# A change to a kernel

A Trainium2 kernel in Tile. Each change is traced through the code before it is run; then its result is given, and at the end why.

## The inputs

From the reference program:

~~~python
kernel_name = 'mk_conv_preact_d2_conv_nhwc128_bc8a62'
~~~

The reference program's inputs, by name, type and shape:

~~~text
x: float32 [1, 256, 256, 128]
L0_conv_kv_x: float32 [1, 256, 256, 128]
L0_conv_bias1: float32 [1, 1, 4, 256, 256]
L0_conv_bias2: float32 [1, 256, 1, 1, 256]
L0_conv_wq: float32 [128, 128]
L0_conv_wk: float32 [128, 128]
L0_conv_wv: float32 [128, 128]
L0_conv_wg: float32 [128, 128]
L0_conv_bg: float32 [128]
L0_conv_wo: float32 [128, 128]
L0_conv_bo: float32 [128]
L1_conv_norm1_w: float32 [1]
L1_conv_norm1_b: float32 [1]
L1_conv_kqv_wr: float32 [3, 1, 8, 16, 8]
L1_conv_kqv_wi: float32 [3, 1, 8, 16, 8]
L1_conv_kqv_bias: float32 [3, 8]
L1_conv_kqv_sw: float32 [3, 8, 1]
L1_conv_kqv_sb: float32 [3, 8]
L1_conv_p_wr: float32 [8, 1, 32, 16]
L1_conv_p_wi: float32 [8, 1, 32, 16]
L1_conv_p_bias: float32 [1]
L1_conv_p_sw: float32 [1, 8]
L1_conv_p_sb: float32 [1]
L1_conv_attn_norm_w: float32 [1]
L1_conv_attn_norm_b: float32 [1]
L1_conv_norm2_w: float32 [4]
L1_conv_norm2_b: float32 [4]
L1_conv_mix_wr: float32 [2, 4, 4, 32, 16]
L1_conv_mix_wi: float32 [2, 4, 4, 32, 16]
L1_conv_mix_bias: float32 [2, 4]
L1_conv_mix_sw: float32 [2, 4, 4]
L1_conv_mix_sb: float32 [2, 4]
L1_conv_mon_w: float32 [4]
L1_conv_mon_b: float32 [4]
~~~

## The kernel

This version passes the check below. Parts that the changes do not touch are left out, as marked.

~~~python
import math
from contextlib import ExitStack
import numpy as np
import concourse.bass as bass
import concourse.tile as tile
from concourse import mybir
from concourse.masks import make_identity
FP = mybir.dt.float32
AF = mybir.ActivationFunctionType
ALU = mybir.AluOpType
AX = mybir.AxisListType
ENG = mybir.EngineType
PSUM = bass.MemoryType.PSUM
DRAM = bass.MemoryType.DRAM
P = 128
# ... lines 16 to 32 left out
def group_stats(nc, pool, psum, mv, gavg, tag):
    mr = pool.tile([P, 2], FP, tag=tag + "_mr", name=tag + "_mr")
    ps = psum.tile([P, 512], FP, tag="a", name=tag + "_ps")
    nc.tensor.matmul(ps[:, 0:1], gavg, mv[:, 0:1], start=True, stop=True)
    nc.scalar.copy(mr[:, 0:1], ps[:, 0:1])
# ... lines 38 to 44 left out
    nc.scalar.copy(gv, ps2[:, 0:1])
# ... lines 46 to 68 left out
        ps = psum.tile([P, 512], FP, tag="a", name=tag + "_ps")
# ... lines 70 to 80 left out
def layer0(tc, I, C, ident, x1d, U, Q2, mv2, groups):
# ... lines 82 to 84 left out
    with ExitStack() as ctx:
# ... lines 86 to 94 left out
        rows = Rows(tc, I, rctx, x1d, U, Q2, mv2, wT, bg, adft, bad, ident)
        steps = rows.run()
        next(steps)
        with tc.tile_pool(name="l0p", bufs=2) as pp, tc.tile_pool(
            name="l0pp", bufs=4, space=PSUM
        ) as ps_p:
# ... lines 101 to 107 left out
            for b in range(NB):
                xb = room[:, 2048 * (1 + b % 5) : 2048 * (2 + b % 5)].rearrange("p (n c) -> p n c", c=P)
                nc.sync.dma_start(xb, xr[b])
                for t in range(4):
                    ps = ps_p.tile([P, 512], FP, tag="a", name=f"xps_{b}_{t}")
                    for k in range(4):
                        nc.tensor.transpose(ps[:, k * P : (k + 1) * P], xb[:, 4 * t + k, :], ident)
                    nc.vector.bn_stats(stats[:, b * 4 + t, :], ps)
                if b == 2:
# ... lines 117 to 119 left out
                    for n in ("wq", "wk", "wv", "wg", "wo"):
# ... lines 121 to 123 left out
                        nc.tensor.transpose(ps[:, 0:P], w, ident)
# ... lines 125 to 127 left out
                        else:
                            nc.scalar.copy(wT[n], ps[:, 0:P])
                    for k, share in ((1, late / NB), (0, 1 - late / NB)):
                        nc.gpsimd.tensor_scalar(gavg[:, k], gavg[:, 0], share, None, ALU.mult)
                if b == 8:
                    rows.prepare(pp, ps_p)
# ... lines 134 to 150 left out
            rows.load(0)
            rows.load(1)
            last = pp.tile([P, 2], FP, name="mv1", bufs=1)
            with tc.manual_schedule(engines={ENG.PE, ENG.Activation, ENG.DVE, ENG.Pool}):
# ... lines 155 to 170 left out
                rows.fold(ps, mr, "wq")
                next(steps)
                rows.fold(ps, mr, "wg")
# ... lines 174 to 176 left out
        with tc.tile_pool(name="l0f", bufs=1) as fp, tc.tile_pool(
            name="l0fp", bufs=1, space=PSUM
        ) as ps_f, tc.tile_pool(name="l0fg", bufs=1, space=PSUM) as ps_g:
# ... lines 180 to 194 left out
            with tc.If(again > 0):
                layer0_general(tc, I, ident, x1d, U, Q2, wT, mr, bg, adft)
# ... lines 197 to 199 left out
def row_sums(nc, U, Q2, mv2, k):
    t = slice(32 * k, 32 * k + 32)
    nc.vector.tensor_reduce(mv2[:, k, 0:1], U[:, 0, t], AX.X, ALU.add)
    nc.vector.tensor_reduce(mv2[:, k, 1:2], Q2[:, t], AX.X, ALU.add)
class Rows:
    def __init__(self, tc, I, ctx, x1d, U, Q2, mv2, wT, bg, adft, bad, ident):
        self.tc, self.I, self.ctx, self.x1d, self.U, self.Q2 = tc, I, ctx, x1d, U, Q2
        self.wT, self.bg, self.adft = wT, bg, adft
        self.bad, self.ident, self.mv2 = bad, ident, mv2
# ... lines 209 to 220 left out
        self.rows, self.raw = {}, {}
# ... lines 222 to 231 left out
    def prepare(self, bp, ps_b):
        nc, I, ident = self.tc.nc, self.I, self.ident
# ... lines 234 to 239 left out
        for h in range(4):
            ps = ps_b.tile([P, 512], FP, tag="a", name=f"b1ps_{h}")
            for c in range(2):
                for j in range(2):
                    nc.tensor.transpose(
                        ps[:, (2 * c + j) * P : (2 * c + j + 1) * P], b1n[:, h, j, c * P : (c + 1) * P], ident
# ... lines 246 to 249 left out
        ps = ps_b.tile([P, 512], FP, tag="a", name="b2ps")
        for c in range(2):
            for j in range(2):
                nc.tensor.transpose(
                    ps[:, (2 * c + j) * P : (2 * c + j + 1) * P], b2n[:, j, c * P : (c + 1) * P], ident
                )
        nc.scalar.copy(self.b2T.rearrange("p c s -> p (c s)"), ps)
    def load(self, g):
        nc = self.tc.nc
        t = self.ld.tile([P, 2, 16, 32], FP, tag="xk", name=f"xk_{g}")
        for k, src in enumerate((self.x, self.kv)):
            pieces = src[2 * g : 2 * g + 2].rearrange("s (b t) c -> t (s b) c", t=32)
            for a in range(4):
                ch = slice(32 * a, 32 * a + 32)
                nc.sync.dma_start(t[ch, k], pieces[:, :, ch])
        self.raw[g] = t
    def run(self):
        tc, NS = self.tc, self.NS
        nc = tc.nc
        ctx, wT, rows, raw = self.ctx, self.wT, self.rows, self.raw
        b1T, b2T, bad = self.b1T, self.b2T, self.bad
        first = ctx.enter_context(tc.tile_pool(name="l0w1", bufs=2))
        ps_a = ctx.enter_context(tc.tile_pool(name="l0a", bufs=4, space=PSUM))
        pairs = {}
        turned = first.tile([P, 6, 512], FP, name="turned", bufs=1)
        def by_columns(out, w, src, start=True, stop=True):
            for h in range(4):
                hd = slice(32 * h, 32 * h + 32)
                nc.tensor.matmul(out[hd], w[:, hd], src, start=start, stop=stop)
        def row(s):
            return pairs[s // 2], slice(256 * (s % 2), 256 * (s % 2) + 256)
# ... lines 281 to 289 left out
        def keys(s):
            p, q = row(s)
            ps = ps_a.tile([P, 512], FP, tag="a", name=f"qk_{s}")
            rows[s] = {"qk": ps}
            by_columns(ps[:, 256:512], wT["wk"], p["kvT"][:, q])
        def project(s):
            p, q = row(s)
            if s not in rows:
                keys(s)
            r = rows[s]
            ps = r.pop("qk")
            by_columns(ps[:, 0:256], self.wn["wq"], p["xT"][:, q])
            r["qkT"] = first.tile([P, 512], FP, tag="qkT", name=f"qkT_{s}")
            nc.scalar.activation(r["qkT"], ps, AF.Identity, bias=self.qb)
        def values(g):
# ... lines 305 to 308 left out
            p["v"] = first.tile([P, 4, P], FP, tag="v", name=f"v_{g}")
            nc.scalar.copy(p["v"].rearrange("p c d -> p (c d)"), ps)
# ... lines 311 to 318 left out
        def scores(s):
            r = rows[s]
            qkT = r["qkT"]
            sc = [ps_s.tile([P, 2, 512], FP, tag=f"s{hp}", name=f"sc_{s}_{hp}") for hp in range(2)]
            for c in range(2):
                for h in range(4):
                    p = slice(32 * h, 32 * h + 32)
# ... lines 326 to 340 left out
        def weigh(s):
            r = rows[s]
            for hp, sc in enumerate(r.pop("sc")):
# ... lines 344 to 355 left out
        def attend(s):
            r = rows.pop(s)
            p, q = row(s)
            ps = ps_a.tile([P, 512], FP, tag="a", name=f"av_{s}")
            for c in range(2):
                for h in range(4):
                    hd = slice(32 * h, 32 * h + 32)
# ... lines 363 to 383 left out
        def store(g):
# ... lines 385 to 387 left out
            for a in range(4):
                ch = slice(32 * a, 32 * a + 32)
                nc.sync.dma_start(pieces[:, :, ch], t[ch])
        def back(g, ps, rows=(0, 1)):
# ... lines 392 to 394 left out
            for s in rows:
                for k in (2 * s, 2 * s + 1):
                    nc.tensor.transpose(ps[:, k * P : (k + 1) * P], p["xT"][:, k * P : (k + 1) * P], self.ident)
                nc.scalar.copy(
# ... lines 399 to 415 left out
        def spectrum(g):
# ... lines 417 to 423 left out
            nc.scalar.copy(
# ... lines 425 to 436 left out
        with tc.manual_schedule(engines={ENG.PE, ENG.Activation, ENG.DVE, ENG.Pool, ENG.SP}):
            values(0)
            turn(1)
            for i in range(0, NS + 1):
# ... lines 441 to 450 left out
                if 0 <= i < NS:
                    exp = rows[i].pop("exp")
# ... lines 453 to 499 left out
def layer0_general(tc, I, ident, x1d, U, Q2, wT, mr, bg, adft):
# ... lines 501 to 503 left out
    with ExitStack() as ctx:
# ... lines 505 to 514 left out
        with tc.For_i(0, NS, 1) as s:
# ... lines 516 to 523 left out
            for j in range(2):
                nc.tensor.transpose(ps[:, j * P : (j + 1) * P], xt[:, j, :], ident)
                nc.tensor.transpose(ps[:, 256 + j * P : 256 + (j + 1) * P], kt[:, j, :], ident)
# ... lines 527 to 549 left out
            for hp in range(2):
# ... lines 551 to 553 left out
                for j in range(2):
                    for hh in range(2):
                        r = slice(32 * (2 * hp + hh), 32 * (2 * hp + hh) + 32)
# ... lines 557 to 571 left out
                for c in range(2):
                    ps = ps_a.tile([P, 512], FP, tag="a", name=f"g_pt{hp}{c}")
                    for k in range(4):
                        nc.tensor.transpose(ps[:, k * P : (k + 1) * P], e[:, k, c * P : (c + 1) * P], ident)
# ... lines 576 to 598 left out
            for j in range(2):
                nc.tensor.transpose(ps[:, j * P : (j + 1) * P], x1[:, j, :], ident)
# ... lines 601 to 605 left out
            nc.scalar.copy(sq, ps[:, 0:256])
# ... lines 607 to 609 left out
def layer1(tc, I, C, ident, x1d, upool, U, Q2, groups, out):
    nc = tc.nc
    NT, H, W = 256, 256, 128
    L = lambda n: I["L1_conv_" + n]
    with ExitStack() as ctx:
        keep = ctx.enter_context(tc.tile_pool(name="keep", bufs=1))
        dram = ctx.enter_context(tc.tile_pool(name="dram", bufs=1, space=DRAM))
        def load_const(pool, name, view=None):
            src = C[name] if view is None else view
            t = pool.tile(list(src.shape), FP, name="k_" + name)
            nc.sync.dma_start(t, src)
# ... lines 621 to 627 left out
        def synth_modes(pool, psum, Z, T, Gd, tag, spare=None, turned=False, chunk=None, ptag="s", gts=None, queues=None,
                        Z0=None):
            both = 512 // T == 4
            for c in range(4) if chunk is None else (chunk,):
                for part in range(1 if both else 2):
# ... lines 633 to 635 left out
                    for ri in range(2) if both else (part,):
                        for jp in range(2):
                            k = 2 * ri + jp if both else jp
                            for i in range(2):
                                for f in range(4):
                                    q = slice(32 * f, 32 * f + 32)
# ... lines 642 to 666 left out
                    for f in range(4):
                        (nc.vector.tensor_copy if f % 2 else nc.scalar.copy)(gt[:, f, :], ps[f])
# ... lines 669 to 680 left out
        head = yctx.enter_context(tc.tile_pool(name="head", bufs=1))
        acol = head.tile([P, 2, 2], FP, name="acol")
# ... lines 683 to 687 left out
        sp = gctx.enter_context(tc.tile_pool(name="sp", bufs=1))
        wp = gctx.enter_context(tc.tile_pool(name="wp", bufs=3))
        psa = gctx.enter_context(tc.tile_pool(name="psa", bufs=3, space=PSUM))
        psg = gctx.enter_context(tc.tile_pool(name="psg", bufs=1, space=PSUM))
        bs1 = load_const(sp, "bsyn")
        at = load_const(sp, "atmean")
# ... lines 694 to 707 left out
        for i, n in enumerate(("kqv_sw", "kqv_sb", "kqv_bias")):
            src = L(n) if i else L(n)[:, :, 0]
            nc.sync.dma_start(hs[:, i, :], src.rearrange("a o -> (a o)").partition_broadcast(P))
# ... lines 711 to 714 left out
        al = sp.tile([P, NT], FP, name="al")
# ... lines 716 to 721 left out
        with tc.manual_schedule(engines=COMPUTE):
# ... lines 723 to 726 left out
            def tokens():
# ... lines 728 to 739 left out
                nc.scalar.copy(mub, ps[:, 0:NT])
# ... lines 741 to 762 left out
                nc.vector.tensor_mul(al, r, n)
                nc.vector.tensor_scalar(al, al, n1[:, 0:1], None, ALU.mult)
                yield
                nc.vector.tensor_mul(be, mub, al)
# ... lines 767 to 769 left out
                for k, src in enumerate((al, be)):
                    for t in range(2):
                        c = (2 * t + k) * P
                        nc.tensor.transpose(ps[:, c : c + P], src[:, t * P : (t + 1) * P], ident)
                nc.scalar.copy(acol.rearrange("p t k -> p (t k)"), ps[:, ::P])
# ... lines 775 to 779 left out
                for i in range(3):
                    nc.vector.tensor_scalar(dg[:, i, :], ident, mrs[:, i : i + 1], None, ALU.mult)
# ... lines 782 to 784 left out
                nc.scalar.copy(rwb, ps[:, P : 2 * P])
                nc.scalar.activation(mrs[:, 0:1], mask, AF.Exp)
                nc.vector.tensor_tensor(bsy, bs1, ps[:, 2 * P : 3 * P], ALU.mult)
                nc.vector.scalar_tensor_tensor(bsy, ps[:, 0:P], at, bsy, ALU.mult, ALU.add)
                yield
            pw, kw, vl = {}, {}, {}
            def weights(k, r):
                def prep512(src, n, sym, dst, name):
                    w = wp.tile([n, 512], FP, tag="w512", name=name + "_w", bufs=2)
                    nc.sync.dma_start(w, src)
# ... lines 795 to 798 left out
                    for c in range(4):
                        nc.tensor.transpose(
                            ps[:, c * n : (c + 1) * n],
                            wt[:, 4 * c : 4 * c + 4, :].rearrange("n g f -> n (g f)"), ident[0:n, 0:n],
# ... lines 803 to 818 left out
                nc.tensor.transpose(ps[:, 0:24], w, ident[0:24, 0:24])
# ... lines 820 to 872 left out
                nc.vector.tensor_add(Wi, Wi, tmp)
                nc.vector.tensor_tensor(tmp, vl["i"], pswb, ALU.mult)
                nc.vector.tensor_add(Wi, Wi, tmp)
                nc.vector.tensor_scalar(nWi, Wi, -1.0, None, ALU.mult)
                yield
            def lows():
                for q in range(0, 8, 2):
                    ps = psa.tile([P, 512], FP, tag="a", name=f"xtps_{q}")
                    for h in range(2):
                        for k in range(2):
                            for j in range(4):
                                f1 = 4 * (q + h) + j
                                f1 -= 32 if f1 >= 16 else 0
                                n = abs(f1)
                                o = ps[32 * j : 32 * j + 32, h * NT : (h + 1) * NT]
                                if f1 == 0:
                                    if k == 0:
                                        nc.tensor.matmul(o, cdft[:, 0, :], Dlo[:, 0, :], start=True, stop=True)
                                else:
                                    kind = (2 if f1 > 0 else 3) if k else 1
                                    nc.tensor.matmul(
                                        o, cdft[:, kind, :], Dlo[:, 2 * n - 1 + k, :], start=(k == 0), stop=(k == 1)
                                    )
                    nc.scalar.copy(XT[:, q : q + 2, :].rearrange("p q t -> p (q t)"), ps)
                    if q == 2:
                        nc.vector.tensor_scalar(xe, XT[0:32, 2, :], wxe, None, ALU.mult)
                    yield
                ps = psa.tile([P, 512], FP, tag="a", name="xlps")
                for r in range(2):
                    for s in range(4):
                        for k in range(2):
                            for i in range(4):
                                f = 4 * i + s
                                f1 = f if f < 8 else f - 16
                                n = abs(f1)
                                o = ps[32 * i : 32 * i + 32, r * NT : (r + 1) * NT]
                                if f1 == 0:
                                    if k == 0:
                                        nc.tensor.matmul(o, cxlo[:, r, 0, s, :], Dlo[:, 0, :], start=True, stop=False)
                                else:
                                    kind = (2 if f1 > 0 else 3) if k else 1
                                    nc.tensor.matmul(
                                        o, cxlo[:, r, kind, s, :], Dlo[:, 2 * n - 1 + k, :],
                                        start=(s == 0 and k == 0), stop=(s == 3 and k == 1),
                                    )
                        if s == 1:
                            yield
                    nc.vector.scalar_tensor_tensor(
                        Xlo[:, r, :], ps[:, r * NT : (r + 1) * NT], wlo[:, 0:1], al, ALU.mult, ALU.mult
                    )
                    yield
                nc.vector.scalar_tensor_tensor(
                    Xlo[0:1, 0, :], be[0:1, :], wlo[0:1, 0:1], Xlo[0:1, 0, :], ALU.mult, ALU.add
                )
                nc.vector.tensor_copy(Xlo[:, 2, :], Xlo[:, 1, :])
                nc.vector.memset(Xlo[0:1, 2, :], 1.0)
                nc.vector.tensor_copy(Xlo[0:1, 1, :], Xlo[0:1, 0, :])
                yield
            ks = [1, 2, 0] + list(range(3, 32))
            gps = [psg.tile([P, NT], FP, name="gps_0"), psg.tile([P, P], FP, name="gps_1")]
            D = {}
            def modes(k):
                ps = psa.tile([P, 512], FP, tag="d", name=f"dps_{k}")
                for hf in range(2):
                    f = 64 * hf + 2 * k
                    last = f == 126
                    nc.tensor.matmul(
                        ps[64 * hf : 64 * hf + 64, :], bdft[:, 0, :], U[:, f : f + 2, :],
                        start=True, stop=not last,
                    )
                    if last:
                        nc.tensor.matmul(ps[64:128, NT:], bdft[:, 1, :], U[:, 128, :], start=False, stop=True)
                D[k] = wp.tile([P, 2, NT], FP, tag="D", name=f"D_{k}")
                d = D[k].rearrange("p a t -> p (a t)")
                if k < 8:
                    nc.vector.tensor_scalar(d, ps, mask, None, ALU.mult)
                else:
                    nc.vector.tensor_copy(d, ps)
                    if k == 8:
                        nc.vector.memset(D[k][0:15, 0, :], 0.0)
# ... lines 953 to 964 stand in the diff
            next(streams[0][1])
            for n, k in enumerate(ks):
                if n + 2 < 32:
                    modes(ks[n + 2])
                for a in range(2):
                    gram(D[k][:, a, :], D[k][:, a, :], n == 0 and a == 0, False)
                for first, stream in streams:
                    if n >= first:
                        next(stream, None)
            for _, stream in streams:
# ... lines 975 to 992 stand in the diff
            wsyn = load_const(late, "wsyn")
            esyn = load_const(late, "esyn")
            bfwd = load_const(late, "bfwd")
            efwd = load_const(late, "efwd")
            om0 = late.tile([P, 2], FP, name="om0")
            mpT = late.tile([P, 2, NT], FP, name="mpT")
            for t in range(2):
                for b in range(2):
                    ps = psa.tile([P, 512], FP, tag="a", name=f"fvps_{t}_{b}")
                    for q in range(4):
                        nc.tensor.transpose(
                            ps[:, q * P : (q + 1) * P], XT[:, 4 * b + q, t * P : (t + 1) * P], ident
                        )
                    nc.scalar.copy(
                        FV[:, t, :, :, 16 * b : 16 * b + 16].rearrange("p r g f -> p (r g) f"),
                        ps.rearrange("p (f x) -> p x f", x=32),
                    )
                nc.vector.tensor_scalar(
                    Tm[:, t].rearrange("p r g f -> p (r g f)"),
                    FV[:, t].rearrange("p r g f -> p (r g f)"), acol[:, t, 0:1], None, ALU.mult,
                )
                nc.vector.tensor_add(Tm[:, t, 0, 0, 0:1], Tm[:, t, 0, 0, 0:1], acol[:, t, 1:2])
            nc.gpsimd.memset(om0[:, 1:2], 2.0)
            nc.gpsimd.tensor_copy(om0[:, 0:1], wsyn[:, 1:2])
        gctx.close()
        NB = 2048
        x1v = x1d.rearrange("(a p) h w -> p a (h w)", p=P)
        xp = yctx.enter_context(tc.tile_pool(name="xp", bufs=2))
        def load_x1(a, u):
            t = xp.tile([P, 2, NB // 2], FP, tag="xt", name=f"xt_{a}_{u}", bufs=3)
            for sc in range(2):
                nc.sync.dma_start(t[:, sc], x1v[:, sc, u * NB // 2 : (u + 1) * NB // 2])
            return t
        xts = {(0, u): load_x1(0, u) for u in range(3)}
        par = _Held(tc.tile_pool(name="spb", bufs=1))
        same4 = load_const(par.pool, "same4")
        sel4 = load_const(par.pool, "sel4")
        ch4 = par.pool.tile([4, 6], FP, name="ch4")
        for i, src in enumerate(
            (L("norm2_w"), L("norm2_b"), L("mix_sb")[0], L("mix_sb")[1], L("mon_w"), L("mon_b"))
        ):
            nc.sync.dma_start(ch4[:, i : i + 1], src.unsqueeze(1))
        an = sp3.tile([P, 2], FP, name="an")
        nc.sync.dma_start(an[:, 0:1], L("attn_norm_w").partition_broadcast(P))
        nc.sync.dma_start(an[:, 1:2], L("attn_norm_b").partition_broadcast(P))
        s4 = par.pool.tile([4, 2, 4], FP, name="s4")
        for l in range(2):
            with nc.allow_non_contiguous_dma(reason="16 elements"):
                nc.sync.dma_start(s4[:, l], L("mix_sw")[l].rearrange("o i -> i o"))
        sp = hctx.enter_context(tc.tile_pool(name="sp2", bufs=1))
        wp = hctx.enter_context(tc.tile_pool(name="wp2", bufs=2))
        psa = hctx.enter_context(tc.tile_pool(name="psa2", bufs=4, space=PSUM))
        psg0 = hctx.enter_context(tc.tile_pool(name="psg0", bufs=4, space=PSUM))
        pT, pr, kf = {}, {}, {}
        mT = sp.tile([P, 2, NT], FP, name="mT")
        Z = sp.tile([P, 4, 2, NT], FP, name="Z")
        def features(o):
            t = wp.tile([P, 2, NT], FP, tag="qt", name=f"qt_{o}")
            kf[o] = wp.tile([P, 2, NT], FP, tag="kf", name=f"kf_{o}")
            nc.scalar.activation(t[:, 0, :], Xlo[:, 1, :], AF.Identity, scale=pim[:, o : o + 1])
            nc.scalar.activation(t[:, 1, :], Xlo[:, 0, :], AF.Identity, scale=npim[:, o : o + 1])
            nc.vector.scalar_tensor_tensor(
                kf[o][:, 0, :], Xlo[:, 0, :], prm[:, o : o + 1], t[:, 0, :], ALU.mult, ALU.add
            )
            nc.vector.scalar_tensor_tensor(
                kf[o][:, 1, :], Xlo[:, 1, :], am[:, o : o + 1], t[:, 1, :], ALU.mult, ALU.add
            )
        def products(o):
            ps = psa.tile([P, 512], FP, tag="a", name=f"sps_{o}")
            for t in range(2):
                for r in range(2):
                    nc.tensor.matmul(
                        ps[:, t * NT : (t + 1) * NT], Xlo[:, 2 * r, t * P : (t + 1) * P], kf[o][:, r, :],
                        start=(r == 0), stop=(r == 1),
                    )
            return ps
        def softmax(o, ps):
            p = pr[o] = wp.tile([P, 2, NT], FP, tag="pr", name=f"pr_{o}", bufs=3)
            st = wp.tile([P, 4], FP, tag="st", name=f"st_{o}")
            p1 = p.rearrange("p t s -> p (t s)")
            nc.vector.scalar_tensor_tensor(
                p1, G.rearrange("p t s -> p (t s)"), hq[:, 0, o : o + 1], ps, ALU.mult, ALU.add
# ... lines 1075 to 1084 left out
        def turn_p(o):
            ps = psa.tile([P, 512], FP, tag="a", name=f"ptps_{o}")
            for sc in range(2):
                for t in range(2):
                    nc.tensor.transpose(
                        ps[:, sc * NT + t * P : sc * NT + (t + 1) * P], pr[o][:, t, sc * P : (sc + 1) * P], ident
                    )
            pT[o] = wp.tile([P, 2, NT], FP, tag="pT", name=f"pT_{o}")
            nc.scalar.copy(pT[o].rearrange("p s t -> p (s t)"), ps)
# ... lines 1094 to 1120 left out
        with tc.manual_schedule(engines=COMPUTE):
# ... lines 1122 to 1145 left out
            for sc in range(2):
                nc.vector.tensor_scalar(mpT[:, sc, :], mT[:, sc, :], acol[:, sc, 0:1], None, ALU.mult)
                d = mpT[:, sc, sc * P : (sc + 1) * P]
                nc.vector.tensor_add(d, d, ident)
# ... lines 1150 to 1153 left out
            for sc in range(2):
                nc.tensor.matmul(
                    ps[0:1, 0:NT], acol[:, sc, 1:2], mT[:, sc, :], start=(sc == 0), stop=(sc == 1)
# ... lines 1157 to 1164 left out
            nc.scalar.copy(m1[0:1, :], ps[0:1, NT:])
# ... lines 1166 to 1197 left out
        def image(ps, gs, bs, rows=range(4)):
            for k, n in enumerate(rows):
                for j in range(4):
                    q = slice(32 * j, 32 * j + 32)
                    nc.tensor.matmul(
                        ps[j][:, k * W : (k + 1) * W], gs[q, n, :], bs[q, :],
                        start=False, stop=(k == len(rows) - 1),
                    )
        def skip(ps, src, blk, stop):
            parts = src if isinstance(src, list) else [src]
            for k, part in enumerate(parts):
                n = slice(k * 4 // len(parts), (k + 1) * 4 // len(parts))
                for j in range(4):
                    for i in range(4):
                        r, o = slice(32 * i, 32 * i + 32), slice(32 * (i ^ j), 32 * (i ^ j) + 32)
# ... lines 1213 to 1216 left out
        def load_modes(gs, Gd, b, tt=None):
            for j in range(4):
                q = slice(32 * j, 32 * j + 32)
# ... lines 1220 to 1239 left out
        sp = sp3
        hstat = sp.tile([P, 64, 6], FP, name="hstat")
        ystat = sp.tile([P, 2, 64, 6], FP, name="ystat")
        with tc.tile_pool(name="psb", bufs=4, space=PSUM) as psa:
# ... lines 1244 to 1269 left out
            def tile(self, name):
                return self.pool.tile([P, 512], FP, tag=self.tag, name=name)
# ... lines 1272 to 1289 left out
        def y_blocks(a, psum, lo, hi, also=None):
            tt = slice(a * P, (a + 1) * P)
# ... lines 1292 to 1330 left out
        class Sums:
            def __init__(self, wp):
                self.wp, self.tiles = wp, []
            def __call__(self, u, xt):
# ... lines 1335 to 1343 left out
                px = slice(u * HB, (u + 1) * HB)
# ... lines 1345 to 1350 left out
        def mix_modes(mk, acc, F, l, tag, cs):
            T, G, n = P, P // 4, len(cs)
            cs = slice(cs[0], cs[0] + n)
# ... lines 1354 to 1358 left out
            def products(k):
                made = mk("m", [P, 4, G, 4], f"{tag}m_{cs.start}_{k}")
                for q in range(of):
# ... lines 1362 to 1364 left out
                    (nc.gpsimd if n < 4 and (k + q) % 3 == 2 else nc.vector).tensor_tensor(
                        made[:, q * n : (q + 1) * n], bc(f, 3, 4), bc(w, 2, G), ALU.mult
# ... lines 1367 to 1369 left out
            for k in range(0, 16, of):
# ... lines 1371 to 1374 left out
                for q in range(of):
                    i, x, r, dst = steps[k + q]
                    nc.tensor.matmul(
                        acc[dst][:, cs.start * T : cs.stop * T], ident, now[:, q * n * T : (q + 1) * n * T],
                        start=(i == 0 and x == 0), stop=(i == 3 and x == 1),
                    )
        def mixed(mk, acc, tag):
            by_c = [z.rearrange("p (c t) -> p c t", c=4) for z in acc]
            Z = mk("f", [P, 4, 2, P], tag + "Z")
            nc.scalar.copy(Z[:, :, 0, :], by_c[0])
# ... lines 1385 to 1391 left out
        def norm(wp, mk, psum, h, sq, tag):
# ... lines 1393 to 1404 left out
            nc.vector.tensor_scalar(dg, ident, left, None, ALU.mult)
# ... lines 1406 to 1411 left out
        def first_modes(a, wp, mk, psum, gts):
            h = halves[a]
            F = mk("F", [P, 4, 2, P], f"F0_{a}")
# ... lines 1415 to 1433 left out
            nc.vector.tensor_scalar(dg[:, 0, :], ident, rho, None, ALU.mult)
            nc.vector.tensor_scalar(dg[:, 1, :], ident, sig, None, ALU.mult)
# ... lines 1436 to 1452 left out
            for c in range(4):
# ... lines 1454 to 1459 left out
                if c == 1:
# ... lines 1461 to 1464 left out
                    nc.tensor.matmul(ps[:, 256:257], ident, ch[:, 2:3], start=False, stop=True)
                    nc.vector.tensor_copy(h.col[:, 13:14], ps[:, 256:257])
                    turned = mk("m", [P, 4, P], f"turned_{a}")
                    for j in range(4):
                        t = turned[:, j].rearrange("k (b d x) -> k b d x", b=2, d=2)
                        nc.vector.tensor_copy(
                            t[:, :: (-1 if j & 2 else 1), :: (-1 if j & 1 else 1)],
                            ident.rearrange("k (b d x) -> k b d x", b=2, d=2),
# ... lines 1473 to 1479 left out
        def first_images(a, wp, yp, psk, pst, first=None):
# ... lines 1481 to 1498 left out
            def add_w(b):
# ... lines 1500 to 1503 left out
                for s in todo:
                    px = slice(s * HB, (s + 1) * HB)
                    nc.scalar.activation(t[:, px], hb[b][:, px], AF.Identity, scale=h.col[:, 3:4])
                for s in todo:
                    px = slice(s * HB, (s + 1) * HB)
                    nc.gpsimd.tensor_tensor(t[:, px], t[:, px], ys.pop((b, s)), ALU.add)
                    nc.gpsimd.dma_start(wd[:, b * NB + s * HB : b * NB + (s + 1) * HB], t[:, px])
            if first is None:
                load(0)
            else:
                ys[0], gss[0] = first
# ... lines 1515 to 1517 left out
            for b in range(17):
# ... lines 1519 to 1533 left out
                if b > 0:
                    turned = by_turn(hb[b - 1])
                    hT = {}
                    for j in (1, 2, 3, 0):
                        ps = pst.tile(f"htps_{a}_{b}_{j}")
                        for n in range(4):
                            nc.tensor.transpose(ps[:, n * P : (n + 1) * P], turned[:, j, n, :], ident)
                        t = hT[j] = wp.tile([P, 512], FP, tag="hT", name=f"hT_{a}_{b}_{j}", bufs=4)
                        if j == 0:
                            (nc.scalar.copy if a else nc.vector.tensor_copy)(t, ps)
# ... lines 1544 to 1555 left out
                if b > 0:
# ... lines 1557 to 1564 left out
                    nc.scalar.copy(yA, psA)
# ... lines 1566 to 1570 left out
        def turned_blocks(h):
            for i in range(4):
                r = slice(32 * i, 32 * i + 32)
# ... lines 1574 to 1594 left out
        def second_modes(a, wp, mk, psum, gts, yts):
            h = halves[a]
            F = mk("F", [P, 4, 2, P], f"F1_{a}")
# ... lines 1598 to 1633 left out
            for k, t in enumerate(mix_modes(mk, acc, F, 1, f"z{a}", range(0, 2))):
# ... lines 1635 to 1667 left out
        class LastModes:
            def __init__(self, op):
                self.op = op
            def load(self):
                tile = lambda tag, bufs, n, name: xp.tile([P, 2, n], FP, tag=tag, name=name, bufs=bufs)
                rows = halves[1].Yd.rearrange("h (r f) t -> h r (f t)", r=2)
                self.low = [tile("xt", 3, 1024, f"YT0_{k}") for k in range(2)]
                for k in range(2):
                    nc.sync.dma_start(self.low[k], rows[0:P, :, 1024 * k : 1024 * k + 1024])
                self.high = [tile("yt", 2, 512, f"YT1_{k}") for k in range(2)] + [tile("xt", 3, 1024, "YT1_2")]
                at = (slice(0, 512), slice(512, 1024), slice(1024, 2048))
                for lo, hi in ((0, 96), (96, P)):
                    for t, c in zip(self.high, at):
                        nc.sync.dma_start(t[lo:hi], rows[P + lo : P + hi, :, c])
# ... lines 1682 to 1687 left out
            def synth(self, c, banks, gt, engines):
                Z = self.Z
                for ri in range(2):
                    for jp in range(2):
                        k = 2 * ri + jp
                        for i in range(2):
                            for f in range(4):
                                q = slice(32 * f, 32 * f + 32)
# ... lines 1696 to 1700 left out
                for f in range(4):
                    (nc.vector.tensor_copy if engines[f] else nc.scalar.copy)(gt[:, f, :], banks[f])
# ... lines 1703 to 1710 left out
            def run(self, psq, o1):
# ... lines 1712 to 1714 left out
                F = op.tile([P, 4, 2, P], FP, tag="ya", name="F1_1", bufs=2)
# ... lines 1716 to 1733 left out
                for k in range(2):
                    nc.scalar.copy(
# ... lines 1736 to 1739 left out
                G = P // 4
                def group(k, n):
                    made = xp.tile([P, 2, 2, G, 4], FP, tag="gs", name=f"z1m_{k}_{n}", bufs=3)
                    pool = n % 3 == 2
                    for q in range(2):
                        i, (x, r, dst) = n // 2, ((0, "r", 0), (1, "n", 0), (0, "i", 1), (1, "r", 1))[2 * (n % 2) + q]
                        src = F[:, 2 * k : 2 * k + 2] if pool else fw[k]
                        f = src[:, :, x, :].rearrange("p c (g i) -> p c g i", i=4)[:, :, :, i]
                        w = mixw[r][:, 2 * k : 2 * k + 2, 16 + 4 * i : 20 + 4 * i]
                        (nc.gpsimd if pool else nc.vector).tensor_tensor(
                            made[:, q], bc(f, 3, 4), bc(w, 2, G), ALU.mult
                        )
                    for q in range(2):
                        nc.tensor.matmul(
                            acc[k][:, n % 2].rearrange("p c t -> p (c t)"), ident,
# ... lines 1755 to 1768 left out
                for r in range(2):
                    nc.scalar.copy(Z[:, 1, r, :], acc[0][:, r, 1])
# ... lines 1771 to 1783 left out
                nc.scalar.copy(Z[:, 2:4, 0, :], acc[1][:, 0])
# ... lines 1785 to 1799 left out
                nc.vector.tensor_scalar(dg, ident, left, None, ALU.mult)
# ... lines 1801 to 1821 left out
        def output(a, b, gs, w, psk):
# ... lines 1823 to 1831 left out
            for s in range(2):
                px = slice(b * NB + s * HB, b * NB + (s + 1) * HB)
# ... lines 1834 to 1854 left out
        class Output1:
            def __init__(self, op):
                self.op, self.ld, self.w, self.blocks = op, {}, {}, {}
            def load(self, k):
                px = slice(k * HB, (k + 1) * HB)
# ... lines 1860 to 1901 left out
        with tc.manual_schedule(engines=COMPUTE | {ENG.SP}):
            with tc.tile_pool(name="psy", bufs=8, space=PSUM) as psy:
# ... lines 1904 to 1909 left out
            with tc.tile_pool(name="mp0", bufs=1) as wp:
# ... lines 1911 to 1914 left out
            with tc.tile_pool(name="hp0", bufs=2) as wp:
                run(first_images(0, wp, xp, bq, br))
            with tc.tile_pool(name="mp1", bufs=1) as wp:
# ... lines 1918 to 1928 left out
                for k, _ in enumerate(iter(lambda: next(m0), None)):
# ... lines 1930 to 1942 left out
            with tc.tile_pool(name="hp1", bufs=2) as hp:
# ... lines 1944 to 1959 left out
            with tc.tile_pool(name="mpq3", bufs=1, space=PSUM) as psq:
                last.run(psq, o1)
            with tc.tile_pool(name="opk1", bufs=8, space=PSUM) as psk:
                o1.run(Banks(psk, "k"))
def constants():
# ... lines 1965 to 1977 left out
    cols = []
    for lo, hi in ((0, 8), (8, 16), (16, 33)):
        cols += [(0, f) for f in range(lo, hi)] + [(1, f) for f in range(max(lo, 1), min(hi, 32))]
    q = 8192.0 ** 0.25
    b = np.zeros((2, W, 64))
    for k, (sin, f) in enumerate(cols):
# ... lines 1984 to 1989 left out
    for k, (sin, f) in enumerate(cols[:31]):
# ... lines 1991 to 2057 left out
def conv_preact_d2(tc, I, C, out):
    nc = tc.nc
    NT, H, W = 256, 256, 128
    with tc.tile_pool(name="top", bufs=1) as top, tc.tile_pool(name="x1p", bufs=1, space=DRAM) as xd:
        ident = top.tile([P, P], FP, name="ident")
        make_identity(nc, ident)
        x1d = xd.tile([NT, H, W], FP, name="x1d")
        held = _Held(tc.tile_pool(name="up", bufs=1, side="right"))
        U = held.pool.tile([P, 129, NT], FP, name="U")
# ... lines 2067 to 2069 left out
        layer0(tc, I, C, ident, x1d, U, Q2, mv2, g2)
        layer1(tc, I, C, ident, x1d, held, U, Q2, g2, out)
# ... lines 2072 to 2079 left out
def kernel(**inputs):
# ... lines 2081 to 2088 left out
    I = {n: dram_in(f"in_{n}_dram", inputs[n]) for n in _INS}
    C = {n: dram_in(f"const_{n}_dram", a) for n, a in constants().items()}
# ... lines 2091 to 2095 left out
~~~

## The check

Each version is built for the chip and then run in the instruction-level simulator with its race detector on. The run must end, and the outputs must be finite and agree with the reference within bounds. A version can fail by a data race, a semaphore race, a deadlock, NaN or inf, wrong values, a read of memory that it has not written, or a refusal by the build. The simulator fills memory that was never written with NaN and refuses most reads of bytes that still belong to an earlier tile. Tile gives a tile its slot at its first write; tiles of one tag take their slots in the order in which the code first writes them, while other ready work may be reordered; a deadlock over slots is found when the kernel is built.

## Change 1, to the kernel above

~~~diff
--- before.py
+++ after.py
@@ -953,12 +953,12 @@
                 if k < 17:
                     nc.scalar.copy(Dlo[:, 2 * k : 2 * k + 2, :].rearrange("p a t -> p (a t)"), ps[0:31, :])
             def gram(lhs, rhs, start, stop):
-                for k in range(2):
-                    for m in (0, 64):
-                        nc.tensor.matmul(
-                            gps[k][m : m + 64], lhs[:, k * P + m : k * P + m + 64], rhs[:, k * P : NT],
-                            start=start, stop=stop,
-                        )
+                for k, at in ((0, 0), (1, 64), (2, 64), (3, 0)):
+                    first = 64 * k
+                    nc.tensor.matmul(
+                        gps[k // 2][at : at + 64, first % P : first % P + NT - first],
+                        lhs[:, first : first + 64], rhs[:, first:], start=start, stop=stop,
+                    )
             streams = [(0, tokens()), (8, weights(0, "r")), (15, weights(1, "i")), (23, both_weights()), (19, lows())]
             modes(ks[0])
             modes(ks[1])
@@ -975,18 +975,35 @@
                 for _ in stream:
                     pass
             gram(xe, xe, False, True)
-            graw = sp.tile([P, P], FP, name="graw")
-            nc.scalar.copy(graw, gps[0][:, P:NT])
+            graw = sp.tile([P, 192], FP, name="graw")
+            graw1 = sp.tile([P, P], FP, name="graw1")
+            low64, high64 = slice(0, 64), slice(64, P)
+            nc.scalar.copy(graw, gps[0][:, 64:NT])
+            nc.vector.memset(graw1[low64, low64], 0.0)
+            nc.vector.tensor_copy(graw1[high64], gps[1][high64])
+            nc.vector.tensor_copy(graw1[low64, high64], gps[1][low64, high64])
             upool.release_now()
             late = ctx.enter_context(tc.tile_pool(name="late", bufs=1, side="right"))
             hctx = ctx.enter_context(ExitStack())
             low = hctx.enter_context(tc.tile_pool(name="low", bufs=1, side="right"))
             G = low.tile([P, 2, NT], FP, name="G")
-            nc.vector.scalar_tensor_tensor(G[:, 0, :], gps[0], acol[:, 0, 0:1], al, ALU.mult, ALU.mult)
             ps = psa.tile([P, 512], FP, tag="a", name="gtps")
-            nc.tensor.transpose(ps[:, 0:P], graw, ident)
-            nc.vector.scalar_tensor_tensor(G[:, 1, P:NT], gps[1], acol[:, 1, 0:1], al[:, P:NT], ALU.mult, ALU.mult)
-            nc.vector.scalar_tensor_tensor(G[:, 1, 0:P], ps[:, 0:P], acol[:, 1, 0:1], al[:, 0:P], ALU.mult, ALU.mult)
+            nc.tensor.matmul(ps[high64, 0:64], graw[:, 0:64], ident[:, low64], start=True, stop=True)
+            nc.tensor.transpose(ps[:, P:NT], graw[:, 64:192], ident)
+            nc.tensor.matmul(ps[low64, NT : NT + P], ident[:, high64], graw1, start=True, stop=True)
+            for k, half in enumerate((high64, low64)):
+                nc.tensor.matmul(
+                    ps[high64, NT + 64 * k : NT + 64 * k + 64], graw1[:, high64], ident[:, half],
+                    start=True, stop=True,
+                )
+            def tokens_gram(t, src, rows, cols):
+                nc.vector.scalar_tensor_tensor(
+                    G[rows, t, cols], src, acol[rows, t, 0:1], al[rows, cols], ALU.mult, ALU.mult
+                )
+            tokens_gram(0, gps[0][low64], low64, slice(0, NT))
+            tokens_gram(0, gps[0][high64, 64:NT], high64, slice(64, NT))
+            tokens_gram(0, ps[high64, 0:64], high64, low64)
+            tokens_gram(1, ps[:, P : 2 * NT - P], slice(0, P), slice(0, NT))
             FV = low.tile([P, 2, 2, 16, 32], FP, name="FV")
             Tm = low.tile([P, 2, 2, 16, 32], FP, name="Tm")
             bs4 = load_const(late, "bsyn")
~~~

### Trace

1. The diff, hunk by hunk.
- Hunk 1, `gram`: four 64-row blocks of the 256×256 Gram matrix (call it R = lhsᵀ·rhs), each computing only columns `first:`. It touches PSUM tiles `gps[0]` ([128,256]) and `gps[1]` ([128,128]) in pool `psg`, with new partition and column slices.
- Hunk 2a: `graw` grows from [128,128] to [128,192]; new `graw1` [128,128] in pool `sp`, filled by one memset and two VectorE copies from `gps[1]`.
- Hunk 2b: `gtps` (tag "a", one bank) now gets four matmuls and a transpose; `G` is written by four `tokens_gram` calls.

2. `gram` by hand, NT=256, P=128. The end of the column slice is `first % P + NT - first`.
- k=0, at=0: first=0, out `gps[0][0:64, 0:256]`, lhs cols 0:64, rhs 0:256. Holds R[0:64, 0:256].
- k=1, at=64: first=64, out `gps[0][64:128, 64:256]`, rhs 64:256, 192 wide on both sides. Holds R[64:128, 64:256].
- k=2, at=64: first=128, out `gps[1][64:128, 0:128]`, rhs 128:256. Holds R[128:192, 128:256].
- k=3, at=0: first=192, out `gps[1][0:64, 64:128]`, rhs 192:256. Holds R[192:256, 192:256].
All widths match and lie inside the tiles. The row halves of `gps[1]` are swapped. Never written: `gps[0][64:128, 0:64]` and `gps[1][0:64, 0:64]`.

3. Does one group's `start` clear another's bits? The Trainium skill, "PSUM — Partial Sum Buffer", states that a first matmul clears the written-bits of its whole bank on the quadrants it writes, and that groups in different quadrants are independent. In each tile one group owns partitions 0–63 and the other 64–127; the two live tiles are in different banks. `start` is true only at n=0, a=0 (k=1 of `ks`), where all four blocks start once. The middle trips and n=31, a=1 pass False and accumulate on the same columns. `gram(xe, xe, False, True)` slices the free axis of `xe` up to 256, as `XT[0:32, 2, :]` supplies. No clash.

4. Does the first copy read unwritten PSUM? `nc.scalar.copy(graw, gps[0][:, 64:NT])` reads columns 64:256 on all partitions: k=0 wrote the low half and k=1 the high half. So graw[p, j] = R[p, 64+j], fully defined.

5. `graw1`. The memset covers [0:64, 0:64]. `graw1[high64]` takes `gps[1][64:128, 0:128]`, written by k=2. `graw1[low64, high64]` takes `gps[1][0:64, 64:128]`, written by k=3. The three regions are disjoint and cover the tile; the hole in `gps[1]` is skipped. With A=R[128:192,128:192], B=R[128:192,192:256], Dd=R[192:256,192:256]: graw1 = [[0, Dd],[A, B]]. All three instructions are on VectorE, which may read PSUM; each copy has one PSUM input and keeps its partitions.

6. The writes into `gtps`, with out = lhsTᵀ·rhs.
- `ps[high64, 0:64]`: lhsT `graw[:, 0:64]` (K=128, M=64), rhs `ident[:, low64]`. out[m,n] = graw[n,m] = R[n, 64+m] = R[64+m, n] by symmetry. This fills the hole of `gps[0]`. Rows 64–127 of `graw` are finite and meet zeros.
- Transpose into `ps[:, 128:256]` of `graw[:, 64:192]` = R[0:128, 128:256], giving R[128+m, n]. This is the same block as the old `graw`.
- `ps[low64, 256:384]`: lhsT `ident[:, high64]`, rhs `graw1`. out[m,n] = graw1[64+m, n] = R[128+m, 128+n], that is [A, B].
- k=0, half=high64: `ps[high64, 256:320]`, out[m,n] = graw1[64+n, 64+m] = R[128+n, 192+m] = R[192+m, 128+n], Bᵀ.
- k=1, half=low64: `ps[high64, 320:384]`, out[m,n] = graw1[n, 64+m] = Dd[n,m] = R[192+m, 192+n].
So `ps[:, 128:384]` = R[128:256, 0:256] in natural row order; the swap is undone.

7. Is the symmetry valid? Both call sites pass the same operand twice, `gram(D[k][:, a, :], D[k][:, a, :], ...)` and `gram(xe, xe, ...)`, so R = Rᵀ. The identity products add only zeros, in fp32.

8. Do five starts in one bank damage each other? The same skill page says a first matmul clears bits, not data, and notes that packed non-accumulating writes each flagged first are fine. Every one of these has `start=True, stop=True` or is a transpose, the regions are disjoint, and nothing accumulates afterwards. Data written earlier stays readable.

9. Do row tiles collide in the bank? All five instructions take operands over partitions 0–127, so they share one row position; only the column tile differs, at 0 or 64. The Trainium skill, "TensorE: Matmul & The Clock Gate", allows output starts at 0/32/64/96 and states that matmuls complete in program order. In `gram`, each call's four matmuls read the same partitions too. Legal on both counts.

10. The readers.
- `gps[0][low64]` → `G[0:64, 0, 0:256]`.
- `gps[0][high64, 64:NT]` → `G[64:128, 0, 64:256]`.
- `ps[high64, 0:64]` → `G[64:128, 0, 0:64]`.
- `ps[:, P : 2*NT - P]` = 128:384, 256 wide → `G[:, 1, 0:256]`.
`G` is covered completely. The unwritten `ps[0:64, 0:128]`, `ps[64:128, 64:128]` and `ps[:, 384:512]` are outside every read. The scaling acol[p,t,0]·al[p,col] uses matching rows and columns, equal to the removed lines element by element.

11. Operand rules for `scalar_tensor_tensor`: one PSUM tensor input, one SBUF tensor input `al[rows, cols]`, a pointer scalar `acol[rows, t, 0:1]`. The two SBUF operands start on the same partition, 0 or 64, and so do source and output. The two-SBUF-tensor hang pattern needs a second SBUF tensor stream, which is absent.

12. Ordering. ScalarE reads `gps[0]` for `graw` and VectorE reads it for `G`; Tile serializes two engines on one bank of a tensor. VectorE reads of `gtps` follow the TensorE writes by the same tracking. The removed lines carried no explicit waits. On VectorE the order is memset, two copies, four `tokens_gram`; TensorE needs only `graw`, `graw1` and `ident`, all produced earlier in program order, so no cycle forms. Tag "a" still gets one tile here, and PSUM bank use is unchanged.

13. SBUF space: `sp` grows by 64×4 + 128×4 = 768 bytes per partition. The other tiles of `sp`, `wp` and the outer pools are in lines left out, so the total cannot be formed. `U` alone takes 132,096 bytes and is live while `graw1` is written, before `upool.release_now()`; this is the one point the printed lines leave open.

14. Weighing. Every read lands on written bytes, the reconstructed R matches the old one, and the accumulation groups sit in separate quadrants. The riskiest new access is `ps[:, P : 2*NT - P]`, which needs all 128×256 elements; the transpose into `ps[:, P:NT]`, the matmul into `ps[low64, NT : NT + P]` and the loop over `(high64, low64)` close it. The matmul reading all of `graw1` is closed by `nc.vector.memset(graw1[low64, low64], 0.0)`. The residual risk is a space refusal over 768 bytes. The version is expected to pass.

Verdict before the run: it passes the check (chance of passing: 88 in 100).

### Result

The version passed the check. It also gave the right result on a Trainium2 chip.

## Why change 1 passed

A near version read memory that it had not written, or went out of bounds:

~~~text
RuntimeError: Attempt to read data for sbuf tensor graw_23673 (id: 2095) accessed memory that's potentially conflicting with
  - e_254_0_22343 (line 331, 
~~~

From that version to this one:

~~~diff
--- before.py
+++ after.py
@@ -976,11 +976,11 @@
                     pass
             gram(xe, xe, False, True)
-            graw = sp.tile([P, 2, P], FP, name="graw")
+            graw = sp.tile([P, 192], FP, name="graw")
+            graw1 = sp.tile([P, P], FP, name="graw1")
             low64, high64 = slice(0, 64), slice(64, P)
-            upper = sp.tile([64, 64], FP, name="upper")
-            nc.vector.tensor_copy(upper, gps[0][low64, high64])
-            nc.scalar.copy(graw[:, 0], gps[0][:, P:NT])
-            nc.vector.tensor_copy(graw[high64, 1], gps[1][high64, 0:P])
-            nc.vector.tensor_copy(graw[low64, 1, high64], gps[1][low64, high64])
+            nc.scalar.copy(graw, gps[0][:, 64:NT])
+            nc.vector.memset(graw1[low64, low64], 0.0)
+            nc.vector.tensor_copy(graw1[high64], gps[1][high64])
+            nc.vector.tensor_copy(graw1[low64, high64], gps[1][low64, high64])
             upool.release_now()
             late = ctx.enter_context(tc.tile_pool(name="late", bufs=1, side="right"))
@@ -989,13 +989,12 @@
             G = low.tile([P, 2, NT], FP, name="G")
             ps = psa.tile([P, 512], FP, tag="a", name="gtps")
-            nc.tensor.matmul(ps[high64, 0:64], upper, ident[low64, low64], start=True, stop=True)
-            nc.tensor.transpose(ps[:, P:NT], graw[:, 0], ident)
-            nc.tensor.matmul(ps[low64, NT : NT + P], ident[:, high64], graw[:, 1], start=True, stop=True)
-            nc.tensor.matmul(
-                ps[high64, NT : NT + 64], graw[high64, 1, high64], ident[high64, high64], start=True, stop=True
-            )
-            nc.tensor.matmul(
-                ps[high64, NT + 64 : NT + P], ident[low64, low64], graw[low64, 1, high64], start=True, stop=True
-            )
+            nc.tensor.matmul(ps[high64, 0:64], graw[:, 0:64], ident[:, low64], start=True, stop=True)
+            nc.tensor.transpose(ps[:, P:NT], graw[:, 64:192], ident)
+            nc.tensor.matmul(ps[low64, NT : NT + P], ident[:, high64], graw1, start=True, stop=True)
+            for k, half in enumerate((high64, low64)):
+                nc.tensor.matmul(
+                    ps[high64, NT + 64 * k : NT + 64 * k + 64], graw1[:, high64], ident[:, half],
+                    start=True, stop=True,
+                )
             def tokens_gram(t, src, rows, cols):
                 nc.vector.scalar_tensor_tensor(
~~~

The weakest place is `matmul(ps[low64, NT : NT + P], ident[:, high64], graw1, ...)`. It streams all 128×128 elements of `graw1`, but only three 64×64 blocks come from `gps[1]`, because `gram` never writes `gps[1][0:64, 0:64]`. `nc.vector.memset(graw1[low64, low64], 0.0)` fills the fourth block.

The deciding rule comes from the check and the message: every byte an operand of a plain matmul covers must have been written under that tile's name, even where it only meets zeros of `ident`.

Of `graw[:, 1]` the near version wrote only `graw[high64, 1]` and `graw[low64, 1, high64]`, then passed all of `graw[:, 1]` to the same matmul. The block `graw[low64, 1]`, columns 0:64, was unwritten. The message reports a read of `graw_23673` conflicting with `e_254_0_22343`, likely the earlier owner of those bytes. It names no instruction, but this matmul is the only printed read of `graw` that covers unwritten bytes; every other one lies inside written regions. On a chip, finite stale bytes would vanish against zeros and a NaN or inf pattern would not (not run).

The near version also wrote one bank from operands on `low64` and on `high64`. The Trainium skill, "PSUM — Partial Sum Buffer", says different row tiles cannot access one bank at the same time (not run). In the passing version all five writes into `gtps` take operands over all 128 partitions.

The trace in hindsight. Step 5 decided it by showing that the memset and two copies cover `graw1`. Step 14 tied the memset to the matmul that reads the whole tile, though it ranked that read behind `ps[:, P : 2*NT - P]`; the near version broke at the matmul. Step 9 closed the row-tile risk. Step 13 rested on left-out pool contents; its 768 and 132,096 bytes recount correctly, and the successful build settles the space doubt. Step 3 took the shape of `xe` from the line that writes it, the allocation being left out; the correct outputs settle that.

To carry over. When a change computes only some blocks of a symmetric matrix and rebuilds the rest with identity-slice matmuls, check each matmul operand's full partition and column range against the writes to that tile. Include the blocks that only meet zeros of the identity.
